# A change to a kernel

A Trainium2 kernel in raw Bass. Each change is traced through the code before it is run; then its result is given, and at the end why.

## The inputs

From the reference program:

~~~python
kernel_name = 'mk_decoder_postln_d2_seqx_r4_847a3f'
~~~

The reference program's inputs, by name, type and shape:

~~~text
x: float32 [16, 128, 512]
ctx_512: float32 [16, 128, 128]
L0_attn_wq: float32 [512, 512]
L0_attn_bq: float32 [512]
L0_attn_wk: float32 [128, 512]
L0_attn_bk: float32 [128]
L0_attn_wv: float32 [128, 512]
L0_attn_bv: float32 [128]
L0_attn_wo: float32 [512, 512]
L0_attn_bo: float32 [512]
L0_xattn_Wq: float32 [2048, 512]
L0_xattn_w_kc_q: float32 [16, 128, 384]
L0_xattn_w_kc_kv: float32 [16, 128, 128]
L0_xattn_W_qr: float32 [16, 384, 64]
L0_xattn_W_kr: float32 [16, 128, 64]
L0_xattn_Wo: float32 [512, 2048]
L0_ffn_w1: float32 [1408, 512]
L0_ffn_w2: float32 [1408, 512]
L0_ffn_w3: float32 [512, 1408]
L1_attn_Wqkv: float32 [512, 1536]
L1_attn_bqkv: float32 [1536]
L1_attn_Wout: float32 [512, 512]
L1_attn_bout: float32 [512]
L1_attn_slopes: float32 [16]
L1_xattn_Wq: float32 [512, 512]
L1_xattn_Wkv_expand: float32 [1024, 128]
L1_xattn_Wout: float32 [512, 512]
L1_ffn_gate_weight: float32 [8, 512]
L1_ffn_gate_up_weights: float32 [8, 704, 512]
L1_ffn_down_weights: float32 [8, 512, 352]
L1_ffn_shared_gate_up: float32 [1408, 512]
L1_ffn_shared_down: float32 [512, 704]
~~~

## The kernel

This version passes the check below. Parts that the changes do not touch are left out, as marked.

~~~python
import concourse.bass as bass
from concourse import mybir
from contextlib import ExitStack
F32 = mybir.dt.float32
F32R = mybir.dt.float32r
U32 = mybir.dt.uint32
ALU = mybir.AluOpType
ACT = mybir.ActivationFunctionType
AX = mybir.AxisListType.X
P = 128
B = 16
DM = 512
C = DM // P
GT = 4
G = B // GT
N = GT * P
H = 16
D = DM // H
# ... lines 19 to 41 left out
        self.S, self.xth, self.xtl, self.bank_of = S, xth, xtl, bank_of
        self.full, self.hi, self.lo = sem("xt_full"), sem("xt_hi"), sem("xt_lo")
    def on_pe(self, pe, t):
        S = self.S
# ... lines 46 to 82 left out
class Late:
    def __init__(self, S, sb, sem, rows):
        self.S, self.rows = S, rows
# ... lines 86 to 95 left out
    def on_dve_normalize(self, dve):
        for k, (st, row) in enumerate(zip(self.st, self.rows)):
            dve.wait_ge(self.rs, k + 1)
            x = self.S.X[:, row, :]
            dve.tensor_scalar(x, x, st.mv[:, 0:1], st.rs[:, 0:1], ALU.subtract, ALU.mult).then_inc(self.normed, 1)
# ... lines 101 to 115 left out
class Phase:
# ... lines 117 to 120 left out
    def sb(self, name, shape, dt=F32):
        return self.ctx.enter_context(self.nc.sbuf_tensor(f"{self.name}_{name}", shape, dt))
# ... lines 123 to 159 left out
def attention_phase(nc, S, kind, w):
# ... lines 161 to 163 left out
    soft = kind != "decay"
    bias = kind != "causal"
    scale = D ** -0.5
    NPP = 2 if soft else 4
    with Phase(nc, kind) as phase:
# ... lines 169 to 184 left out
        pt = sb("pt", [P, 2, H, P])
# ... lines 186 to 189 left out
        if soft:
            pr = sb("pr", [P, 2, 8, P])
            nb = sb("nb", [P, 2, 8])
            sums, rec = sb("sums", [P, 2, H]), sb("rec", [P, 2, H])
            spread = sb("spread", [P, DM])
            rts, on = sb("rts", [P, DM]), sb("on", [P, 2, DM])
            maskr, identr = sb("maskr", [P, P], F32R), sb("identr", [P, P], F32R)
# ... lines 197 to 201 left out
        if bias:
# ... lines 203 to 210 left out
        if kind == "decay":
            dec = sb("dec", [P, H, P])
# ... lines 213 to 219 left out
        else:
            ws = [pr[:, :, :, :].rearrange("p s h n -> p (s h n)"), pt[:, 1, :, :].rearrange("p h n -> p (h n)")]
            turn_q = pt[:, 1, 8:8 + C + 1, :]
# ... lines 223 to 232 left out
        s_full, max_done, exp_done = sem("s_full"), sem("max_done"), sem("exp_done")
        pt_full, pt_done, rec_done, spread_done = sem("pt_full"), sem("pt_done"), sem("rec_done"), sem("spread_done")
# ... lines 235 to 247 left out
        if soft:
# ... lines 249 to 257 left out
        for b in range(B + 2):
            for h in range(2):
                if b < B:
                    plan.append(("S", b, h))
                if soft and h == 0 and b >= 2:
# ... lines 263 to 271 left out
                if kind == "gqa" and b < B - GT and 2 * (b % GT) + h == 2 * GT - 1:
                    plan.append(("v", b // GT + 1, 1))
                if kind == "gqa" and b < B and (2 * b + h) % 8 in (2, 4, 6):
                    plan.append(("mag", b // GT, (2 * b + h) % 8 // 2 - 1))
                if soft:
                    if h == 0 and 1 <= b <= B:
                        plan += [("T", b - 1, 1), ("rec", b - 1, 0)]
                    if h == 0 and b >= 2:
                        plan.append(("out", b - 2, 0))
                    if h == 0 and 1 <= b <= B:
                        plan.append(("rt", b - 1, 0))
                    if kind == "gqa" and (b, h) == (GT, 0):
                        plan.append(("kr", 0, 0))
                    if h == 1 and b < B:
                        plan.append(("T", b, 0))
                    if h == 1 and 1 <= b <= B:
                        plan.append(("pv", b - 1, 0))
                elif 1 <= b <= B:
                    plan.append(("pv" if h == 0 else "out", b - 1, 0))
        act_plan = list(plan)
        for k, e in enumerate(act_plan):
            j = k
            while e[0] in ("x", "c", "nx", "nc") and act_plan[j - 1][0] in ("S", "lo"):
                act_plan[j], act_plan[j - 1] = act_plan[j - 1], act_plan[j]
                j -= 1
        banked = [e for e in plan if e[0] in ("x", "c", "q", "k", "v", "rt", "pv", "out", "nx", "nc", "nq", "nk", "nv")]
        place = {e: k for k, e in enumerate(banked)}
        by_act = [e for e in banked if e[0] == "rt" or kind == "decay" and e[0] == "k"]
        by_dve = [e for e in banked if e not in by_act]
        act_frees = {e: k + 1 for k, e in enumerate(by_act)}
        dve_frees = {e: k + 1 for k, e in enumerate(by_dve)}
        halved = [e for e in banked if e[0] in ("x", "c", "nx", "nc") or not soft and e[0] == "pv"]
        hi_of = {e: k + 1 for k, e in enumerate(halved)}
        def bank_of(e):
            return S.bank[8 - NPP + place[e] % NPP]
        def wait_freed(eng, e):
            if e in act_frees:
# ... lines 309 to 316 stand in the diff
        if bias:
            loads += [(bqk[:, :], w["bqk"]), (bvr[:, :], w["bv"]), (bor[:, :], w["bo"])]
        if kind == "gqa":
            loads += [(bsw[:, :], w["bqk_swapped"]), (brp[:, :, :], S.rope_cols)]
        if kind == "decay":
            loads += [(slp[:, :], w["slopes"])]
        n_loads = len(loads)
        blocks = ExitStack()
        block = blocks.enter_context(nc.Block())
        @block.sync
        def _(sp):
            for c in range(C if kind != "causal" else 0):
                sp.dma_start(ws[0][:, c * DM:(c + 1) * DM], w["q"][:, c, :]).then_inc(wq_in[c], 16)
            if kind == "causal":
                sp.dma_start(ws[1][:, :], w["o"].rearrange("p c n -> p (c n)")).then_inc(ws_in[1], 16)
                sp.dma_start(cs[:, :, :], S.ctx_dram).then_inc(x_in[0], 16)
            for p, (src, hi, lo) in enumerate(pieces):
                if p == 0 or kind == "causal":
                    continue
                if kind == "gqa" and p >= 2:
                    sp.wait_ge(ws_turned, C + p - 2)
                elif p == 2:
                    sp.wait_ge(wq_lo, C)
                elif p == 3:
                    sp.wait_ge(ws_lo, 1)
                n = src.shape[1] * src.shape[2]
                sp.dma_start(ws[p % 2][:, 0:n], src.rearrange("p c n -> p (c n)")).then_inc(ws_in[p % 2], 16)
                if kind == "gqa" and p >= 1:
                    sp.dma_start(S.X[:, p * GT:(p + 1) * GT, :], S.x_dram[:, p * GT:(p + 1) * GT, :]).then_inc(x_in[p], 16)
                if kind == "gqa" and p == 1:
                    for dst, src in loads:
                        sp.dma_start(dst, src).then_inc(const_in, 16)
                    for dst, src in S.tables:
                        sp.dma_start(dst[:, :], src).then_inc(S.loaded, 16)
            if kind == "gqa":
                sp.dma_start(S.ahead.kr, S.latent["kr"]).then_inc(kr_in, 16)
                sp.dma_start(S.ahead.kv[:, :, :], S.ctx_dram).then_inc(S.kv_in, 16)
                sp.dma_start(S.ahead.fold[0][:, :], S.latent["fold"][0]).then_inc(S.fold_in[0], 16)
                sp.wait_ge(kr_lo, 1)
                sp.dma_start(S.ahead.fold[1][:, :], S.latent["fold"][1]).then_inc(S.fold_in[1], 16)
                sp.wait_ge(S.loaded, 16 * len(S.tables))
            if kind == "decay":
                sp.wait_ge(zero_set, 1)
                with sp.Fori(0, SLOTS // P) as i:
                    for slots in (S.x_slots, S.y_slots):
                        rows = slots.rearrange("(i p) n -> i p n", p=P)[bass.ds(i, 1)].rearrange("o p n -> (o p) n")
                        sp.dma_start(rows, zeros[:, :]).then_inc(slots_zero, 16)
                sp.dma_start(S.s_slots.rearrange("(p i) n -> p (i n)", p=P), zeros[:, 0:TILES]).then_inc(slots_zero, 16)
                sp.wait_ge(slots_zero, 32 * (SLOTS // P) + 16)
                sp.dma_start(next_c, S.ctx_dram[:, 0:GT, :]).then_inc(next_c_in, 16)
                sp.wait_ge(pp_full, place[("v", G - 1, GT - 1)] + 1)
                sp.wait_ge(s_full, 2 * (B - GT))
                sp.dma_start(next_q, S.cross["q"].rearrange("p c n -> p (c n)")).then_inc(next_q_in, 16)
                for i, n in enumerate("kv"):
                    sp.dma_start(next_kv[:, i, :], S.cross[n].rearrange("p c n -> p (c n)")).then_inc(next_kv_in, 16)
        @block.gpsimd
        def _(pool):
            if kind == "decay":
                pool.memset(zeros[:, :], 0.0).then_inc(zero_set, 1)
            if kind == "causal":
                late.on_pool(pool)
            if bias:
                pool.wait_ge(const_in, 16 * n_loads)
            def bias_row(b, h):
                pool.wait_ge(pp_full, place[("x", b, h)] + 1)
                row = S.X[:, GT * b + h, :]
                pool.tensor_tensor(out=row, in0=row, in1=bor[:, :], op=ALU.add).then_inc(x_biased, 1)
            for k, (what, b, h) in enumerate(plan):
                if kind == "decay" and (what, b, h) == ("q", 0, 1):
                    late.on_pool(pool)
                if bias and (what, b, h) == ("S", 0, 0):
                    for _, g, i in [e for e in plan[:k] if e[0] == "x"]:
                        bias_row(g, i)
                if what == "x" and bias and k > plan.index(("S", 0, 0)):
                    bias_row(b, h)
                elif what == "rec":
                    pool.wait_ge(rec_done, b + 1)
                    if b >= 1:
                        pool.wait_ge(pp_full, place[("rt", b - 1, 0)] + 1)
                    by_head = rec[:, b % 2, :].rearrange("p (r j) -> p j r", j=4).unsqueeze(3).broadcast_to((P, 4, 4, D))
                    pool.tensor_copy(spread[:, :].rearrange("p (j r d) -> p j r d", r=4, d=D), by_head).then_inc(spread_done, 1)
                elif what == "out" and b < normed_here:
                    pool.wait_ge(ve_done, b + 1)
                    pool.tensor_tensor(out=st[b % 2].rs[:, :], in0=st[b % 2].ve[:, :], in1=S.mhalf[:, :],
                                       op=ALU.pow).then_inc(rs_done, 1)
        @block.scalar
        def _(act):
            ac = Chain(act, act_chain)
            if kind == "gqa":
                act.dma_start(turn_q, S.rope_turn).then_inc(turn_in, 16)
            else:
                for dst, src in loads:
                    act.dma_start(dst, src).then_inc(const_in, 16)
# ... lines 410 to 426 left out
            def constants():
                if soft:
                    if kind == "gqa":
                        act.wait_ge(S.loaded, 16 * len(S.tables))
                    act.activation(identr[:, :], S.ident[:, :], ACT.Copy).then_inc(const_hi, 1)
                    act.activation(maskr[:, :], (S.tril if kind == "gqa" else S.causal)[:, :], ACT.Copy).then_inc(const_hi, 1)
                if loads:
                    act.wait_ge(const_in, 16 * len(loads))
                if kind == "decay":
                    ac.link(act.activation(nslp[:, :], slp[:, :], ACT.Copy, scale=-1.0))
                    for r in range(4):
                        for j in range(4):
                            a = act.activation(dec[:, 4 * r + j, :], S.dist[:, :], ACT.Exp,
# ... lines 440 to 442 left out
                act.dma_start(tw[:, :, :, :], S.ternary[:, :, :, g * P:(g + 1) * P]).then_inc(tw_in, 16)
            if kind == "causal":
                constants()
            for e in act_plan:
                what, b, h = e
                if what in ("x", "c", "nx", "nc"):
                    act.wait_ge(pp_full, place[e] + 1)
                    dst = xgh[:, :, h * P:(h + 1) * P] if what in ("x", "nx") else four(cgh)
                    act.activation(dst, four(bank_of(e)), ACT.Copy).then_inc(pp_hi, 1)
                elif what == "nwq":
                    act.wait_ge(next_q_in, 16)
                    for c in range(C):
                        act.activation(wqh[:, c, :], next_q[:, c * DM:(c + 1) * DM], ACT.Copy).then_inc(next_q_hi, 1)
                elif what == "nwkv":
                    act.wait_ge(next_kv_in, 32)
                    for i, hi in enumerate((nkh, nvh)):
                        act.activation(hi[:, 0, :], next_kv[:, i, :], ACT.Copy).then_inc(next_kv_hi, 1)
                elif what == "wo":
                    act.wait_ge(ws_in[1], 16)
                    act.activation(flat(woh), ws[1], ACT.Copy).then_inc(ws_hi, 1)
                elif what in "qkv" and b == 0 and h == 0:
                    if what == "q":
                        split_q()
                        if kind == "gqa":
                            ternary_quarter(0)
                    split("qkv".index(what) + 1)
                    if what == "v":
                        constants()
                if what == "k" and e in act_frees:
                    act.wait_ge(pp_full, place[e] + 1)
                    act.activation(kt[:, b % 2, h, :], bank_of(e), ACT.Identity,
                                   bias=bqk[:, 4 + h:5 + h]).then_inc(free_a, 1)
                elif what == "S" and soft:
                    u = 2 * b + h
                    act.wait_ge(max_done, u + 1)
                    if u >= 2:
                        act.wait_ge(pt_full, u - 1)
# ... lines 480 to 487 stand in the diff
                        act.wait_ge(tw_in, 16 * (b + 1))
                    act.activation(tw[:, :, h, :], tw[:, :, h, :], ACT.Abs,
                                   accum_out=S.tern_part[:, 3 * b + h:3 * b + h + 1]).then_inc(tw_summed, 1)
                    if h == 2 and b < G - 1:
                        act.wait_ge(tw_summed, 3 * b + 3)
                        ternary_quarter(b + 1)
                elif what == "kr":
                    act.wait_ge(kr_in, 16)
                    act.activation(S.ahead.krh[:, :], S.ahead.kr, ACT.Copy).then_inc(kr_hi, 1)
                elif what == "rt":
                    act.wait_ge(pp_full, place[e] + 1)
                    act.activation(rts[:, :], bank_of(e), ACT.Copy).then_inc(free_a, 1)
                elif what == "pv":
                    if soft:
                        wait_freed(act, e)
                        act.activation(oth[:, b % 2, :], on[:, b % 2, :], ACT.Copy).then_inc(oth_done, 1)
                    else:
                        act.wait_ge(pp_full, place[e] + 1)
                        act.activation(oth[:, b % 2, :], bank_of(e), ACT.Copy).then_inc(pp_hi, 1)
        @block.vector
        def _(dve):
            ch = Chain(dve, dve_chain)
            def split(p):
                src, hi, lo = pieces[p]
                n = src.shape[1] * src.shape[2]
                dve.wait_ge(ws_hi, p)
                if kind == "gqa" and p == 1:
                    whole = S.bank[4]
                else:
                    dve.wait_ge(ws_in[p % 2], 16 * (p // 2 + p % 2))
                    whole = ws[p % 2][:, 0:n]
                dve.tensor_tensor(flat(lo), whole, f32(flat(hi)), ALU.subtract).then_inc(ws_lo, 1)
            def constants():
                if kind == "decay":
                    dve.wait_ge(const_hi, 1)
                    upper16 = S.upper[:, :].unsqueeze(1).broadcast_to((P, H, P))
                    ch.link(dve.tensor_tensor(dec[:, :, :], dec[:, :, :], upper16, ALU.mult))
            def normalize(b):
# ... lines 526 to 528 left out
                dve.tensor_scalar(row, row, s.mv[:, 0:1], s.rs[:, 0:1], ALU.subtract, ALU.mult).then_inc(x_normed, 1)
# ... lines 530 to 540 left out
            def biases():
                ch.link(dve.tensor_tensor(bt[:, :], bqk[:, :], brp[:, 0, :], ALU.mult))
                ch.link(dve.tensor_tensor(bsw[:, :], bsw[:, :], brp[:, 1, :], ALU.mult))
                ch.link(dve.tensor_tensor(bqk[:, :], bsw[:, :], bt[:, :], ALU.add))
            for e in plan:
# ... lines 546 to 575 left out
                bank = bank_of(e) if e in place else None
                if what == "nq":
                    dve.tensor_scalar(qt[:, 0, h, :], bank, scale, None, ALU.mult).then_inc(free_d, 1)
                elif what == "nk":
                    dve.tensor_copy(kt[:, 0, h, :], bank).then_inc(free_d, 1)
                elif what == "nv":
                    dve.tensor_copy(v[:, 0, h, :], bank).then_inc(free_d, 1)
                elif what in ("x", "c", "nx", "nc"):
                    dve.wait_ge(pp_hi, hi_of[e])
                    cols = slice(h * P, (h + 1) * P)
                    hi, lo = (xgh[:, :, cols], xgl[:, :, cols]) if what in ("x", "nx") else (four(cgh), four(cgl))
                    dve.tensor_tensor(lo, four(bank), f32(hi), ALU.subtract).then_inc(free_d, 1)
                elif what == "q":
                    dst = qt[:, b % 2, h, :]
                    if kind == "gqa":
                        a = dve.tensor_scalar(dst, bank, bqk[:, h:h + 1], scale, ALU.add, ALU.mult)
                    elif kind == "decay":
                        a = dve.tensor_scalar(dst, bank, bqk[:, h:h + 1], None, ALU.add)
                    else:
                        a = dve.tensor_scalar(dst, bank, scale, None, ALU.mult)
                    a.then_inc(free_d, 1)
                elif what == "k" and e in dve_frees:
                    dst = kt[:, b % 2, h, :]
                    if bias:
                        a = dve.tensor_scalar(dst, bank, bqk[:, 4 + h:5 + h], None, ALU.add)
                    else:
                        a = dve.tensor_copy(dst, bank)
                    a.then_inc(free_d, 1)
                elif what == "v" and kind == "gqa" and h == 0:
                    dve.tensor_scalar(vt[:, :], bank, bvr[:, 0:1], None, ALU.add).then_inc(free_d, 1)
                elif what == "v" and kind == "gqa":
                    dve.tensor_copy(v[:, b % 2, :, :], four(bank)).then_inc(free_d, 1)
                elif what == "v":
                    dst = v[:, b % 2, h, :]
                    if bias:
                        a = dve.tensor_tensor(dst, bank[:, 0:vw], bvr[:, :], ALU.add)
                    else:
                        a = dve.tensor_copy(dst, bank[:, 0:vw])
# ... lines 614 to 624 stand in the diff
                elif what == "T":
# ... lines 626 to 632 stand in the diff
                elif what == "pv" and soft:
                    dve.wait_ge(free_a, act_frees[("rt", b, 0)])
                    dve.tensor_tensor(on[:, b % 2, :], bank, rts[:, :], ALU.mult).then_inc(free_d, 1)
                elif what == "pv":
                    dve.wait_ge(pp_hi, hi_of[e])
                    dve.tensor_tensor(otl[:, b % 2, :], bank, f32(oth[:, b % 2, :]), ALU.subtract).then_inc(free_d, 1)
                elif what == "lo":
                    dve.wait_ge(oth_done, b + 1)
                    dve.tensor_tensor(otl[:, b % 2, :], on[:, b % 2, :], f32(oth[:, b % 2, :]),
                                      ALU.subtract).then_inc(otl_done, 1)
                elif what == "out":
                    row = S.X[:, b, :]
                    if bias:
                        dve.wait_ge(x_biased, b + 1)
                    dve.tensor_tensor(row, row, bank, ALU.add).then_inc(free_d, 1)
                    if b < normed_here:
                        dve.wait_ge(free_d, dve_frees[e])
                        norm_stats(dve, ch, row, st[b % 2], S).then_inc(ve_done, 1)
            if normed_here == B:
                normalize(B - 1)
        @block.tensor
        def _(pe):
            def turn_weights():
                pe.wait_ge(turn_in, 16)
                for c in range(C):
                    for j in range(C):
                        if c == 0:
                            pe.wait_ge(wq_in[j], 16)
                        m = pe.matmul(S.bank[c][:, j * P:(j + 1) * P], ws[0][:, j * DM + c * P:j * DM + (c + 1) * P],
                                      turn_q[:, j, :], start=True, stop=True)
                    m.then_inc(ws_turned, 1)
                pe.wait_ge(ws_in[1], 16)
                for c in range(C):
                    m = pe.matmul(S.bank[4][:, c * P:(c + 1) * P], ws[1][:, c * P:(c + 1) * P], turn_q[:, C, :],
                                  start=True, stop=True)
                m.then_inc(ws_turned, 1)
            if kind == "gqa":
                pe.wait_ge(S.ident_in, 16)
            for e in plan:
# ... lines 672 to 707 left out
                    for c in range(C):
                        m = pe.transpose(bank[:, c * P:(c + 1) * P], S.X[:, GT * b + h, c * P:(c + 1) * P], S.ident[:, :])
                elif what == "c":
                    if b == 1:
                        pe.wait_ge(x_in[0], 16)
                    for t in range(GT):
                        m = pe.transpose(bank[:, t * P:(t + 1) * P], cs[:, GT * b + t, :], S.ident[:, :])
                elif what in ("q", "k"):
                    if kind == "gqa" and e == ("q", 0, 0):
                        turn_weights()
                    if h == 0:
                        wait_freed(pe, ("c", b, 0) if what == "k" and kind == "causal" else ("x", b, GT - 1))
                        if b == 0 and what == "k":
                            pe.wait_ge(ws_lo, 1)
                    wh, wl = (wqh, wql) if what == "q" else (wkh, wkl)
                    src = [(cgh[:, :], cgl[:, :])] if what == "k" and kind == "causal" else \
                        [(xgh[:, c, :], xgl[:, c, :]) for c in range(C)]
                    for c, (xh, xl) in enumerate(src):
                        if b == 0 and h == 0 and what == "q":
                            pe.wait_ge(wq_lo, c + 1)
                        m = products(pe, bank, wh[:, c, cols], wl[:, c, cols], xh, xl, c == 0, c == len(src) - 1)
                elif what == "v" and kind == "gqa":
                    if h == 0:
                        if b == 0:
                            pe.wait_ge(ws_lo, 2)
                        for c in range(C):
                            m = products(pe, bank, wvh[:, c, :], wvl[:, c, :], xgh[:, c, :], xgl[:, c, :], c == 0, c == C - 1)
                    else:
                        wait_freed(pe, ("v", b, 0))
                        for t in range(GT):
                            m = pe.transpose(bank[:, t * P:(t + 1) * P], vt[:, t * P:(t + 1) * P], S.ident[:, :])
                elif what == "v":
                    if h == 0 and b == 0:
                        pe.wait_ge(ws_lo, 2)
                    src = [(cgh[:, cols], cgl[:, cols])] if kind == "causal" else \
                        [(xgh[:, c, cols], xgl[:, c, cols]) for c in range(C)]
                    for c, (xh, xl) in enumerate(src):
                        m = products(pe, bank[:, 0:vw], xh, xl, wvh[:, c, :], wvl[:, c, :], c == 0, c == len(src) - 1)
                elif what == "S":
                    if u == 0 and soft:
                        pe.wait_ge(const_hi, 2)
                    if u % 8 == 0 and not (kind == "causal" and b == 0):
                        wait_freed(pe, ("q", b // GT, C - 1))
                        wait_freed(pe, ("k", b // GT, nk - 1))
# ... lines 752 to 771 stand in the diff
                    if u >= 1:
                        pe.wait_ge(pt_done, u)
                    for c in range(8):
                        m = pe.transpose(S.bank[4 + c // 4][:, (c % 4) * P:(c % 4 + 1) * P], pr[:, h, c, :], S.ident[:, :])
                    m.then_inc(pt_full, 1)
                elif what == "rt":
                    pe.wait_ge(spread_done, b + 1)
                    for j in range(4):
                        m = pe.transpose(bank[:, j * P:(j + 1) * P], spread[:, j * P:(j + 1) * P], S.ident[:, :])
                elif what == "pv":
                    pe.wait_ge(pt_done, 2 * b + 2)
                    if not (kind == "causal" and b < GT):
                        wait_freed(pe, ("v", b // GT, 1 if kind == "gqa" else b % GT))
                    for j in range(1 if kind == "gqa" else 4):
                        for r in range(4):
                            if kind == "gqa":
                                dst, at, p = bank[D * r:D * r + D, :], r, pt[:, b % 2, 4 * r:4 * r + 4, :]
                            else:
                                dst, at, p = bank[D * r:D * r + D, j * P:(j + 1) * P], 4 * j + r, pt[:, b % 2, 4 * r + j, :]
                            m = pe.matmul(dst, v[:, b // GT % 2, b % GT, at * D:at * D + D], p, start=True, stop=True)
                elif what == "out":
                    if soft:
                        pe.wait_ge(otl_done, b + 1)
                    else:
                        wait_freed(pe, ("pv", b, 0))
                    if b == 0:
                        pe.wait_ge(ws_lo, 1 if kind == "causal" else 3)
                    for j in range(C):
                        cols = slice(j * P, (j + 1) * P)
                        m = products(pe, bank, oth[:, b % 2, cols], otl[:, b % 2, cols], woh[:, j, :], wol[:, j, :],
                                     j == 0, j == C - 1)
                if e in place:
                    m.then_inc(pp_full, 1)
        blocks.close()
def latent_phase(nc, S, w):
    T = XH // 2
    GB = 2
# ... lines 809 to 811 left out
    with Phase(nc, "latent") as phase:
# ... lines 813 to 821 left out
        pr, pt = sb("pr", [P, 8, P]), sb("pt", [P, 8, P])
        cth, ctl = sb("cth", [P, 2, N], F32R), sb("ctl", [P, 2, N], F32R)
        fm = sb("fm", [P, 2, XR])
        nb, sums, rec = sb("nb", [P, 8]), sb("sums", [P, 8]), sb("rec", [P, 8])
# ... lines 826 to 831 left out
        t1, t2 = pt[:, 0:4, :], pt[:, 4:8, :]
        turned = {("fv", 0, 0): [(0, 2)], ("q", 0, 0): [(2, 6)], ("q", 0, 1): [(6, 10), (10, 14)], ("fv", 9, 0): [(14, 16)]}
        turns = [rows for part in turned.values() for rows in part]
# ... lines 835 to 838 left out
        s_full, max_done, exp_done, p_norm = sem("s_full"), sem("max_done"), sem("exp_done"), sem("p_norm")
        pt_full, pt_done, out_done, y_free = sem("pt_full"), sem("pt_done"), sem("out_done"), sem("y_free")
        ct_full, ct_hi, ct_lo = sem("ct_full"), sem("ct_hi"), sem("ct_lo")
        ve_done, rs_done, dve_chain = sem("ve_done"), sem("rs_done"), sem("dve_chain")
        heads = lambda g: [("c", g, 0), ("x", g, 0), ("x", g, 1)]
# ... lines 844 to 848 left out
        first = heads(0)[1:] + folds(0) + heads(0)[:1] + folds(1) + ks(0, 0, 1, 2, 3) + folds(2, 3) + qs(0, 0) + folds(4, 5, 6, 7) + qs(0, 1) + folds(8)
        fill = {0: (folds(9, 10), folds(11) + qs(0, 2)),
                1: (folds(12, 13), folds(14, 15) + qs(0, 3)),
                2: (heads(1)[:2], heads(1)[2:] + qs(1, 0)),
                3: (ks(1, 0) + qs(1, 1) + ks(1, 1), qs(1, 2))}
        for g in range(2, NG):
            k = 4 * (g - 1)
            fill |= {k: (heads(g)[:2], heads(g)[2:]), k + 1: (qs(g, 0), ks(g, 0, 1)),
                     k + 2: (qs(g, 1), qs(g, 2)), k + 3: (ks(g, 2, 3), qs(g, 3))}
        fill[4] = (ks(1, 2, 3) + qs(1, 3), heads(2)[:2])
        fill[5] = (heads(2)[2:] + qs(2, 0), ks(2, 0, 1))
        plan = list(first)
        for k in range(len(units) + 2):
# ... lines 862 to 866 left out
            if k < 2:
# ... lines 868 to 874 left out
                continue
# ... lines 876 to 912 left out
        def pair(i):
            return S.psum[:, 2 * i:2 * i + 2, :].rearrange("p a (j n) -> p (a j) n", n=P)
# ... lines 915 to 968 left out
        def _(act):
            act.dma_start(kvr[:, :, :], S.kv_rope).then_inc(kvr_in, 16)
            for e in plan:
# ... lines 972 to 985 left out
                elif what in ("E0", "E1"):
                    u = turn[(b, i)]
                    x = int(what == "E1")
                    if x == 0:
                        act.wait_ge(max_done, u + 1)
                        if u:
                            act.wait_ge(pt_full, u)
                    for j in range(4):
                        c = 4 * x + j
                        a = act.activation(pr[:, c, :], S.bank[x][:, j * P:(j + 1) * P], ACT.Exp,
                                           bias=nb[:, c:c + 1], accum_out=sums[:, c:c + 1])
                    if x:
                        a.then_inc(exp_done, 1)
                elif what == "T":
# ... lines 1000 to 1003 left out
                    act.activation(pt[:, :, :], pair(1), ACT.Copy).then_inc(pt_done, 1)
        @block.vector
        def _(dve):
            ch = Chain(dve, dve_chain)
            def rotate(lo, hi):
                n = hi - lo
                rows, a1, a2 = kv[:, lo:hi, :], t1[:, 0:n, :], t2[:, 0:n, :]
                for s in range(2):
                    to, fro = (slice(k * (P // 2), (k + 1) * (P // 2)) for k in (s, 1 - s))
                    sn = kvr[:, 1, to].unsqueeze(1).broadcast_to((P, n, P // 2))
                    a = dve.tensor_tensor(a1[:, :, to], rows[:, :, fro], sn, ALU.mult)
                ch.link(a)
                ch.link(dve.tensor_tensor(a2, rows, kvr[:, 0, :].unsqueeze(1).broadcast_to((P, n, P)), ALU.mult))
                dve.tensor_tensor(rows, a1, a2, ALU.add).then_inc(kv_rot, 1)
            def normalize(k, b):
# ... lines 1019 to 1021 left out
                dve.tensor_scalar(row, row, s.mv[:, 0:1], s.rs[:, 0:1], ALU.subtract, ALU.mult)
            for e in plan:
# ... lines 1024 to 1026 left out
                for rows in turned.get(e, ()):
# ... lines 1028 to 1046 left out
                elif what in ("q", "k"):
                    dst = (qt if what == "q" else kt)[:, b % 2, 2 * i:2 * i + 2, :]
                    dve.wait_ge(pp_full, place[e] + 1)
                    dve.tensor_copy(dst, S.bank[bank_no[e]].rearrange("p (t n) -> p t n", n=NT)).then_inc(free_d, 1)
                elif what == "S":
                    dve.wait_ge(s_full, turn[(b, i)] + 1)
                    dve.tensor_reduce(nb[:, :], pair(0), AX, ALU.max, negate=True).then_inc(max_done, 1)
                elif what == "N":
                    dve.wait_ge(exp_done, turn[(b, i)] + 1)
                    ch.link(dve.reciprocal(rec[:, :], sums[:, :]))
                    dve.tensor_tensor(pr[:, :, :], pr[:, :, :], rec[:, :].unsqueeze(2).broadcast_to((P, 8, P)),
                                      ALU.mult).then_inc(p_norm, 1)
# ... lines 1059 to 1069 left out
        def _(pe):
            for e in plan:
# ... lines 1072 to 1118 left out
                elif what == "S":
                    u = turn[(b, i)]
                    if u:
                        pe.wait_ge(exp_done, u)
# ... lines 1123 to 1133 left out
                    m.then_inc(s_full, 1)
                elif what == "T":
# ... lines 1136 to 1142 left out
                    for c in range(8):
                        m = pe.transpose(S.bank[2 + c // 4][:, (c % 4) * P:(c % 4 + 1) * P], pr[:, c, :], S.ident[:, :])
                    m.then_inc(pt_full, 1)
                elif what in ("ct0", "ct1"):
                    x = int(what == "ct1")
                    pe.wait_ge(pt_done, turn[(b, i)] + 1)
                    pe.matmul(S.bank[2 + x], kv[:, b, :], pt[:, 4 * x:4 * x + 4, :].rearrange("p j t -> p (j t)"),
# ... lines 1150 to 1166 left out
def ternary_ffn_phase(nc, S, w):
    J = NF0
    with Phase(nc, "ternary") as phase:
# ... lines 1170 to 1240 left out
        def _(dve):
            ch = Chain(dve, dve_chain)
            dve.tensor_reduce(tot[:, :], S.tern_part[:, :].rearrange("p (g m) -> p m g", m=3), AX,
                              ALU.add).then_inc(summed, 1)
            dve.wait_ge(total, 1)
            for m in range(3):
                for s in range(2):
                    sign = 0.5 if s == 0 else -0.5
                    dve.tensor_scalar(thr[:, m, s:s + 1], yb[0][:, m:m + 1], sign / (F0 * DM), sign * 1e-8,
                                      ALU.mult, ALU.add).then_inc(thr_done, 1)
# ... lines 1251 to 1261 left out
            def normalize(g, i):
                row = S.X[:, g * GT + i, :]
                dve.wait_ge(rs_done, g * GT + (i + 1))
                dve.tensor_scalar(row, row, st[i].mv[:, 0:1], st[i].rs[:, 0:1], ALU.subtract, ALU.mult)
            def body(g, first):
                if not first:
                    ch.turn(0, g - 1, 2 * GT)
                for j in range(J + 1):
# ... lines 1270 to 1274 left out
                    if j < J:
# ... lines 1276 to 1279 left out
                        dve.tensor_tensor(hf[:, j % 2, :], sg[:, j % 2, :], up[j % 2][:, :], ALU.mult).then_inc(hf_done, 1)
# ... lines 1281 to 1301 left out
        def _(pe):
# ... lines 1303 to 1308 left out
            def body(g, first):
                toks = bass.ds(g * N, N)
                def ups(dst, m, j):
                    if first:
                        pe.wait_ge(quant, 3 * j + m + 1)
                    for c in range(C):
                        for n, x in enumerate((xth, xtl)):
                            a = pe.matmul(dst[:, :], wq[:, j, m, c * P:(c + 1) * P], x[:, c, toks],
# ... lines 1317 to 1350 left out
def shared_ffn_phase(nc, S, w):
# ... lines 1352 to 1360 left out
    with Phase(nc, "shared") as phase:
# ... lines 1362 to 1375 left out
        before, past = scratch[:, 0, :], scratch[:, :, :].rearrange("p a n -> p (a n)")[:, 0:TILES * E].rearrange("p (i e) -> p i e", e=E)
# ... lines 1377 to 1447 left out
        def _(act):
# ... lines 1449 to 1454 left out
            act.activation(ex[:, :, :], lg[:, :, :], ACT.Exp).then_inc(ex_done, 1)
# ... lines 1456 to 1481 left out
        def _(dve):
# ... lines 1483 to 1497 left out
            b8 = lambda t: t.unsqueeze(2).broadcast_to((P, B, E))
            by_tile = yb[2].rearrange("p (i g e) -> p g i e", i=GT, e=D)[:, :, :, 0:E]
            rc.link(dve.tensor_copy(lg[:, :, :].rearrange("p (g i) e -> p g i e", i=GT), by_tile))
            rc.link(dve.tensor_reduce(mx[:, :], lg[:, :, :], AX, ALU.max))
            dve.tensor_tensor(lg[:, :, :], lg[:, :, :], b8(mx[:, :]), ALU.subtract).then_inc(diff_done, 1)
            dve.wait_ge(ex_done, 1)
            rc.link(dve.tensor_reduce(mx[:, :], ex[:, :, :], AX, ALU.add))
            rc.link(dve.reciprocal(rec[:, :], mx[:, :]))
            rc.link(dve.tensor_tensor(ex[:, :, :], ex[:, :, :], b8(rec[:, :]), ALU.mult))
# ... lines 1507 to 1513 left out
            io = S.iota[:, :].unsqueeze(1).broadcast_to((P, B, E))
            for dst, op in ((low, ALU.min), (high, ALU.max)):
                a = dve.tensor_tensor(dst[:, :], ixf[:, :, 0], ixf[:, :, 1], op)
            rc.link(a)
            for dst, first in ((eq, low), (lg, high)):
                a = dve.tensor_tensor(dst[:, :, :], io, b8(first[:, :]), ALU.is_equal)
# ... lines 1520 to 1522 left out
            dve.tensor_reduce(count[:, :], given[:, :, :].rearrange("p t e -> p e t"), AX, ALU.add).then_inc(given_done, 1)
            weighed = (m8, given_ex)
            for dst, own in zip(weighed, (eq, lg)):
                a = dve.tensor_tensor(dst[:, :, :], ex[:, :, :], own[:, :, :], ALU.mult)
            rc.link(a)
            for k, dst in enumerate(weighed):
                dve.tensor_reduce(S.score[:, k * B:(k + 1) * B], dst[:, :, :], AX, ALU.add)
            low_part(0, CUT, C, 0)
            def positions():
                dve.wait_ge(route_in, 16)
                steps = route[:, 0:MOST].unsqueeze(1).broadcast_to((P, E, MOST))
# ... lines 1534 to 1536 left out
                rc.link(dve.tensor_tensor(pairs[:, :, :], end[:, :].unsqueeze(2).broadcast_to((P, E, MOST)), steps, ALU.is_gt))
                rc.link(dve.tensor_reduce(tiles[:, :], pairs[:, :, :], AX, ALU.add))
                rc.link(dve.tensor_tensor(pairs[:, :, 0:E], earlier, tiles[:, :].unsqueeze(1).broadcast_to((P, E, E)), ALU.mult))
                rc.link(dve.tensor_reduce(start[:, :], pairs[:, :, 0:E], AX, ALU.add))
                rc.link(dve.tensor_scalar(start[:, E - 1:E], tiles[:, E - 1:E], -1.0, float(TILES), ALU.mult, ALU.add))
                rc.link(dve.scalar_tensor_tensor(out=slot[:, :, :], in0=start[:, :].unsqueeze(1).broadcast_to((P, B, E)),
                                                 scalar=float(SN), in1=yb[0][:, 0:B * E].rearrange("p (t e) -> p t e", e=E),
                                                 op0=ALU.mult, op1=ALU.add))
                for k, own in ((0, eq), (1, lg)):
                    a = dve.tensor_tensor(own[:, :, :], own[:, :, :], slot[:, :, :], ALU.mult)
                rc.link(a)
                for k, own in ((0, eq), (1, lg)):
                    a = dve.tensor_reduce(posf[:, k, :], own[:, :, :], AX, ALU.add)
                rc.link(a)
                dve.tensor_copy(S.pos[:, :], posf[:, :, :].rearrange("p k t -> p (k t)")).then_inc(slots_done, 1)
            def owners():
                rc.link(dve.tensor_tensor(end[:, :], start[:, :], tiles[:, :], ALU.add))
                tile_ids = route[:, MOST + E * E:MOST + E * E + TILES]
                rc.link(dve.tensor_tensor(past[:, :, :], tile_ids.unsqueeze(2).broadcast_to((P, TILES, E)),
                                          end[:, :].unsqueeze(1).broadcast_to((P, TILES, E)), ALU.is_ge))
                rc.link(dve.tensor_reduce(owner[:, :], past[:, :, :], AX, ALU.add))
                rc.link(dve.tensor_scalar(owner[:, :], owner[:, :], E - 1.0, None, ALU.min))
                for k in range(2):
                    a = dve.tensor_scalar(turns[:, k, :], owner[:, :], 3.0 * k + 3.0, -3.0, ALU.is_ge, ALU.mult)
# ... lines 1561 to 1567 left out
            def body(s, last):
                if s == 1:
                    low_part(0, [0, WE], 0, B_DONE)
                for m in halves(dve, s):
                    t = m * Q
                    def sums(gg):
# ... lines 1574 to 1579 left out
                    for q in range(Q + 1):
# ... lines 1581 to 1586 left out
                        if q == J + 1:
                            sums(0)
                        if q < Q:
# ... lines 1590 to 1598 left out
                            dve.tensor_tensor(hf[r, q % 2, :], sg[r, q % 2, :], risen[r, :], ALU.mult).then_inc(hf_done, 1)
# ... lines 1600 to 1603 left out
                        if q == Q:
                            sums(1)
            over_experts(dve, body)
        @block.tensor
        def _(pe):
# ... lines 1609 to 1625 left out
            pe.matmul(yb[3], scratch[:, 0, :], S.ident[:, 0:1].broadcast_to((P, N)), start=True, stop=False)
# ... lines 1627 to 1629 left out
            def ranks():
                pe.wait_ge(given_done, 1)
                pe.matmul(yb[0][:, 0:B * E], before[:, :], given[:, :, :].rearrange("p t e -> p (t e)"), start=True, stop=False)
                for t in range(B - 1):
                    n = B - 1 - t
                    pe.matmul(yb[0][:, (t + 1) * E:B * E].rearrange("p (t e) -> p t e", e=E), S.ones_f[:, :],
                              given[:, t:t + 1, :].broadcast_to((P, n, E)), start=False, stop=t == B - 2)
                pe.matmul(yb[1][:, 0:E], S.ones_f[:, :], count[:, :], start=True, stop=True).then_inc(ranked, 1)
            def ups(dst, s, col, toks, first=False):
                for c in range(C):
                    if first:
                        pe.wait_ge(w_lo, c + 1)
                    m = products(pe, dst, up_w(weh, s, c, col), up_w(wel, s, c, col),
# ... lines 1643 to 1689 left out
def expert_ffn_phase(nc, S, w):
# ... lines 1691 to 1697 left out
    with Phase(nc, "expert") as phase:
# ... lines 1699 to 1756 left out
        def _(pool):
# ... lines 1758 to 1787 left out
            def norm(k):
                lo, hi = sets[k]
                pool.wait_ge(ve_done, k + 1)
                pool.tensor_tensor(out=rs[:, lo:hi], in0=ve[:, lo:hi], in1=S.mhalf[:, :].broadcast_to((P, hi - lo)),
# ... lines 1792 to 1804 left out
        def _(act):
# ... lines 1806 to 1831 left out
            for k, (lo, hi) in enumerate(sets):
                act.wait_ge(shift_done, k + 1)
                for t in range(lo, hi):
                    act.activation(S.X[:, t, :], S.X[:, t, :], ACT.Identity, scale=rs[:, t:t + 1],
                                   bias=shift[:, t:t + 1]).then_inc(x_done, 1)
        @block.vector
        def _(dve):
# ... lines 1839 to 1844 left out
            for i in range(TILES):
# ... lines 1846 to 1849 left out
                dve.tensor_tensor(hf[:, i % 2, :], sg[:, i % 2, :], up[i % 2][:, 0:F1], ALU.mult).then_inc(hf_done, 1)
# ... lines 1851 to 1860 left out
            def shifts(k):
                lo, hi = sets[k]
                dve.wait_ge(rs_done, k + 1)
                dve.scalar_tensor_tensor(out=shift[:, lo:hi], in0=mv[:, lo:hi, 0], scalar=-1.0, in1=rs[:, lo:hi],
                                         op0=ALU.mult, op1=ALU.mult).then_inc(shift_done, 1)
# ... lines 1866 to 1885 left out
        def _(pe):
# ... lines 1887 to 1900 left out
            def ups(dst, i, ring, col):
                for c in range(C):
                    at = c * 2 * F1 + col
                    m = products(pe, dst[:, 0:F1], xgh[:, i % 2, c, :], xgl[:, i % 2, c, :],
# ... lines 1905 to 1941 left out
def build(nc, a, out, phases=6):
    with ExitStack() as ctx:
        S = Shared()
        def sb(n, shape, dt=F32):
            return ctx.enter_context(nc.sbuf_tensor(n, shape, dt))
        S.psum = ctx.enter_context(nc.psum_tensor("banks", [P, 8, N], F32))
        S.bank = [S.psum[:, i, :] for i in range(8)]
        S.X = sb("X", [P, B, DM])
        S.ident, S.ones_f = sb("ident", [P, P]), sb("ones_f", [P, P])
        S.mhalf, S.iota = sb("mhalf", [P, 1]), sb("iota", [P, E])
        S.warm = sb("warm", [P, 1])
        S.tern_part = sb("tern_part", [P, 3 * G])
        S.dist = sb("dist", [P, P])
        S.x_dram = a[""]["x"].rearrange("b p n -> p b n")
        S.ctx_dram = a[""]["ctx"].rearrange("b p n -> p b n")
        S.out_dram = out.rearrange("b p n -> p b n")
        S.x_slots, S.y_slots = (nc.dram_tensor(n, (SLOTS, DM), F32).ap() for n in ("x_slots", "y_slots"))
        S.pos, S.free_at = sb("pos", [P, 2 * B], U32), sb("free_at", [P, E], U32)
        S.landed_at = sb("landed_at", [P, E], U32)
        S.s_slots = nc.dram_tensor("s_slots", (SLOTS, 1), F32).ap()
        S.ring, S.owner1 = sb("ring", [P, TILES], U32), sb("owner1", [P, TILES], U32)
        S.score = sb("score", [P, 2 * B])
        S.ternary = a["ternary"]["w"]
        S.rope_turn, S.rope_cols, S.kv_rope = a[""]["rope_turn"], a[""]["rope_cols"], a[""]["kv_rope"]
        S.latent = a["latent"]
        masks = ctx.enter_context(ExitStack())
        S.tril, S.upper, S.causal = (masks.enter_context(nc.sbuf_tensor(n, [P, P], F32)) for n in ("tril", "upper", "causal"))
        loaded, S.ones_set = ctx.enter_context(nc.semaphore("tables_in")), ctx.enter_context(nc.semaphore("ones_set"))
        S.x0_in = [ctx.enter_context(nc.semaphore(f"x0_in{i}")) for i in range(GT)]
        S.fold_in = [ctx.enter_context(nc.semaphore(f"fold_in{i}")) for i in range(2)]
        S.loaded, S.ident_in, S.kv_in = loaded, ctx.enter_context(nc.semaphore("ident_in")), ctx.enter_context(nc.semaphore("kv_in"))
        ahead = ctx.enter_context(ExitStack())
        S.ahead = Ahead(ahead, nc)
        S.tables = [(S.tril, a[""]["tril"]), (S.upper, a[""]["upper"]), (S.causal, a[""]["causal"]), (S.dist, a[""]["dist"]), (S.iota, a[""]["iota"])]
        with nc.Block() as block:
# ... lines 1977 to 1981 left out
            def _(act):
                act.dma_start(S.ident[:, :], a[""]["ident"]).then_inc(S.ident_in, 16)
                act.wait_ge(S.ones_set, 2)
                act.activation(S.warm[:, :], S.mhalf[:, :], ACT.Exp).then_inc(S.ones_set, 1)
# ... lines 1986 to 1999 left out
        S.pair, S.cross = Pair(pair, nc), a["cross1"]
# ... lines 2001 to 2022 left out
def layouts(i):
# ... lines 2024 to 2026 left out
    def rows(t):
        return np.ascontiguousarray(np.broadcast_to(t.reshape(1, -1), (P, t.size)))
# ... lines 2029 to 2072 left out
def tables():
# ... lines 2074 to 2087 left out
    turned = np.zeros((P, DM + P), f)
    turned[n % P, n] = qk[0]
    turned[(n ^ (D // 2)) % P, n] = qk[1]
# ... lines 2091 to 2093 left out
    earlier = np.arange(E)[:, None] > np.arange(E)[None, :]
    route = np.tile(np.concatenate([np.arange(MOST) * SN, earlier.reshape(-1), np.arange(TILES)]), (P, 1))
    o = {"expert.route": route, "ident": np.eye(P), "tril": np.where(d >= 0, 1.0, 0.0), "upper": np.where(d <= 0, 1.0, 0.0),
         "causal": np.where(d >= 0, 0.0, -1e38), "dist": np.maximum(-d, 0), "iota": np.tile(np.arange(E), (P, 1)),
         "rope_turn": turned.reshape(P, C + 1, P), "rope_cols": cols,
# ... lines 2099 to 2114 left out
~~~

## The check

Each version is built for the chip and then run in the instruction-level simulator with its race detector on. The run must end, and the outputs must be finite and agree with the reference within bounds. A version can fail by a data race, a semaphore race, a deadlock, NaN or inf, wrong values, a read of memory that it has not written, or a refusal by the build. The simulator fills memory that was never written with NaN and refuses most reads of bytes that still belong to an earlier tile. The race detector takes semaphore waits and drains, with what follows from them, as order. Queue order serves between TensorE's matmuls and transposes, except in the row-tile case below; on another engine it does not order a compute instruction's write after an earlier compute instruction's read, whatever the distance. It also counts as data races, when nothing orders them, two engines on one PSUM bank and 32-partition quadrant, reads included; two matmuls from different row tiles of one tiling mode into one bank and quadrant; and two Pool instructions in which different Q7 cores both read or both write the same 16 partitions, the cores being counted from each operand's start partition. A wait on an engine's compute instruction covers its earlier compute instructions. Most reads of SBUF or PSUM bytes last written under another tensor's name are refused, padding included.

## Change 1, to the kernel above

~~~diff
--- before.py
+++ after.py
@@ -309,8 +309,12 @@
                 eng.wait_ge(free_a, act_frees[e])
             else:
                 eng.wait_ge(free_d, dve_frees[e])
-        def unit_banks(h):
-            return S.psum[:, 2 * h:2 * h + 2, :].rearrange("p a (j n) -> p (a j) n", n=P)
+        def unit_scores(h):
+            return S.psum[:, 0:4, h * 2 * P:(h + 1) * 2 * P]
+        def by_strip(heads, h):
+            return heads.rearrange("p (r j) n -> p r j n", j=4)[:, :, 2 * h:2 * h + 2, :]
+        def score_of(h, r, i):
+            return S.bank[r][:, (2 * h + i) * P:(2 * h + i + 1) * P]
         def tokens(b):
             return slice((b % GT) * P, (b % GT + 1) * P)
         loads = []
@@ -480,8 +484,10 @@
                     elif kind == "gqa":
                         act.wait_ge(ws_lo, 2)
                     for c in range(8):
-                        a = act.activation(pr[:, h, c, :], S.bank[2 * h + c // 4][:, (c % 4) * P:(c % 4 + 1) * P], ACT.Exp,
-                                           bias=nb[:, h, c:c + 1], accum_out=sums[:, b % 2, 8 * h + c:8 * h + c + 1])
+                        r, i = c // 2, c % 2
+                        head = 4 * r + 2 * h + i
+                        a = act.activation(pr[:, h, c, :], score_of(h, r, i), ACT.Exp,
+                                           bias=nb[:, h, c:c + 1], accum_out=sums[:, b % 2, head:head + 1])
                     a.then_inc(exp_done, 1)
                 elif what == "mag":
                     if h == 0:
@@ -614,11 +620,13 @@
                     a.then_inc(free_d, 1)
                 elif what == "S" and soft:
                     dve.wait_ge(s_full, u + 1)
-                    dve.tensor_reduce(nb[:, h, :], unit_banks(h), AX, ALU.max, negate=True).then_inc(max_done, 1)
+                    dve.tensor_reduce(nb[:, h, :].rearrange("p (r j) -> p r j", j=2),
+                                      unit_scores(h).rearrange("p r (j n) -> p r j n", n=P), AX, ALU.max,
+                                      negate=True).then_inc(max_done, 1)
                 elif what == "S":
                     dve.wait_ge(s_full, u + 1)
-                    dve.tensor_tensor(pt[:, b % 2, 8 * h:8 * h + 8, :], unit_banks(h), dec[:, 8 * h:8 * h + 8, :],
-                                      ALU.mult).then_inc(pt_done, 1)
+                    dve.tensor_tensor(by_strip(pt[:, b % 2, :, :], h), unit_scores(h).rearrange("p r (j n) -> p r j n", n=P),
+                                      by_strip(dec[:, :, :], h), ALU.mult).then_inc(pt_done, 1)
                 elif what == "kr":
                     dve.wait_ge(kr_hi, 1)
                     dve.tensor_tensor(S.ahead.krl[:, :], S.ahead.kr, f32(S.ahead.krh[:, :]), ALU.subtract).then_inc(kr_lo, 1)
@@ -626,7 +634,8 @@
                     dve.wait_ge(pt_full, u + 1)
                     if kind == "gqa" and u == 2:
                         dve.wait_ge(ws_lo, 3)
-                    dve.tensor_copy(pt[:, b % 2, 8 * h:8 * h + 8, :], unit_banks(2)).then_inc(pt_done, 1)
+                    turned = S.psum[:, 4:6, :].rearrange("p a (r j n) -> p (a r) j n", j=2, n=P)
+                    dve.tensor_copy(by_strip(pt[:, b % 2, :, :], h), turned).then_inc(pt_done, 1)
                 elif what == "rec":
                     dve.wait_ge(exp_done, 2 * b + 2)
                     dve.reciprocal(rec[:, b % 2, :], sums[:, b % 2, :]).then_inc(rec_done, 1)
@@ -752,20 +761,19 @@
                     if u >= 2:
                         pe.wait_ge(exp_done if soft else pt_done, u - 1)
                     if soft:
-                        for x in range(2):
-                            pe.matmul(S.bank[2 * h + x], identr[:, :], maskr[:, :].unsqueeze(1).broadcast_to((P, 4, P)),
-                                      start=True, stop=False)
-                    for j in range(4):
-                        for x in range(2):
-                            r = 2 * h + x
+                        for r in range(4):
+                            pe.matmul(S.bank[r][:, h * 2 * P:(h + 1) * 2 * P], identr[:, :],
+                                      maskr[:, :].unsqueeze(1).broadcast_to((P, 2, P)), start=True, stop=False)
+                    for i in range(2):
+                        for r in range(4):
+                            j = 2 * h + i
                             rows = slice(D * r, D * r + D)
                             q = qt[rows, b // GT % 2, j, tokens(b)]
                             k = kt[rows, b // GT % 2, j if nk > 1 else 0, tokens(b)]
-                            dst = S.bank[r][:, j * P:(j + 1) * P]
                             if soft:
-                                m = pe.matmul(dst, q, k, start=False, stop=j == 3)
+                                m = pe.matmul(score_of(h, r, i), q, k, start=False, stop=i == 1)
                             else:
-                                m = pe.matmul(dst, k, q, start=True, stop=True)
+                                m = pe.matmul(score_of(h, r, i), k, q, start=True, stop=True)
                     m.then_inc(s_full, 1)
                 elif what == "T":
                     pe.wait_ge(exp_done, u + 1)
~~~

### Trace

1. The diff, hunk by hunk.
- Hunk 1: `unit_banks(h)` (banks 2h, 2h+1 whole) is replaced by `unit_scores(h)` (banks 0 to 3, columns 256h to 256h+255), `by_strip` (heads 4r+2h, 4r+2h+1) and `score_of(h, r, i)` (bank r, column block 2h+i).
- Hunk 2: the ScalarE Exp reads `score_of(h, c//2, c%2)`, writes `pr[:, h, c, :]`, and accumulates into `sums` at `head = 4r+2h+i`. Waits on `max_done`, `pt_full`, `ws_lo` stay.
- Hunk 3: the VectorE max (soft) and the decay multiply read `unit_scores(h)`; they write `nb[:, h, :]` and `by_strip(pt)`. Semaphores `s_full`, `max_done`, `pt_done` stay.
- Hunk 4: the "T" copy reads banks 4 and 5 as [P, 4, 2, P] and writes `by_strip(pt[:, b % 2], h)`.
- Hunk 5: TensorE issues four mask matmuls of 256 columns into banks 0 to 3, then eight score matmuls into `score_of(h, r, i)`. The wait `pe.wait_ge(exp_done if soft else pt_done, u - 1)` stays.

2. Are all uses of `unit_banks` gone? The printed uses were the max, the decay multiply and the "T" copy, and all three are rewritten. `latent_phase` uses its own `pair(i)`. Lines left out are not judged.

3. Do the head indices agree? Before, bank r, block j held head 4r+j, and c at unit h meant head 8h+c. After, `j = 2 * h + i` and bank r, block j still hold head 4r+j.
- h=0: c=0..7 gives heads 0, 1, 4, 5, 8, 9, 12, 13. h=1 gives 2, 3, 6, 7, 10, 11, 14, 15.
- `nb[:, h, :]` viewed as (r j) with j=2 puts (r, i) at c=2r+i, which is what `bias=nb[:, h, c:c + 1]` reads with `r, i = c // 2, c % 2`.
- The transpose puts `pr[:, h, c, :]` into bank 4+c//4, block c%4. In `turned`, a=c//4, inner r=(c%4)//2, j=c%2, so (a r)=c//2. The element lands at head 4(c//2)+2h+c%2 of `pt`, which is the head "pv" reads as `pt[:, b % 2, 4 * r + j, :]`.
- `sums` gets all 16 heads across h=0 and h=1 before `dve.wait_ge(exp_done, 2 * b + 2)`. `dec` is written as `dec[:, 4 * r + j, :]` and read through the same `by_strip`.
The arithmetic is the same as before.

4. Are the operands legal? The max input is [P, 4, 2, 128] from PSUM in fp32, one PSUM input; `nb` view is [P, 4, 2]. The decay multiply has one PSUM input and one SBUF input, each [P, 4, 2, 128]. Each mask matmul writes 256 columns of one bank, and each score matmul 128. No buffer is added, so space is unchanged. Nothing here points to a refusal.

5. Do the written-bits survive? The Trainium skill, "PSUM — Partial Sum Buffer", states that a start matmul clears the bits of the whole bank on the quadrants it writes, leaving data alone. For u=1, the mask matmul with `start=True` into bank 0, columns 256 to 511, clears the bits of columns 0 to 255. Unit 0's group there closed with `stop=i == 1` earlier on the same engine. The mask sets the bits on columns 256 to 511, and the `start=False` matmuls add there. The sums are right.

6. Row tiles on TensorE: bank r receives score matmuls only from `rows = slice(D * r, D * r + D)`, for both h. One bank, one row tile, so the rule on different row tiles is not touched. The mask matmul is a full 128-row matmul, another tiling mode.

7. What keeps TensorE out of a bank that another engine is reading? The only printed guard is `if u >= 2: pe.wait_ge(exp_done if soft else pt_done, u - 1)`, with u=2b+h. It says units 0 to u-2 are read. Before the change unit u-1 sat in the other two banks, so this was enough. After the change unit u-1 sits in the same banks 0 to 3, all 128 partitions, in the other column half. The same skill page says two engines on one bank and quadrant collide even at disjoint columns, and the check counts this as a data race. The question is whether another wait covers unit u-1.

8. First trip, soft kinds, b=0. TensorE order: ("S",0,0), the entries between, ("S",0,1), ("T",0,0).
- ("S",0,0) ends with `m.then_inc(s_full, 1)`, so `s_full`=1.
- VectorE passes `dve.wait_ge(s_full, u + 1)` and reads banks 0 to 3, columns 0 to 255; `max_done`=1. ScalarE passes `act.wait_ge(max_done, u + 1)` and reads the same banks.
- ("S",0,1) has u=1: `u >= 2` is false, `u == 0` is false, `u % 8 == 0` is false. It writes banks 0 to 3, columns 256 to 511, with no wait of its own.
- The first TensorE wait on `exp_done` is `pe.wait_ge(exp_done, u + 1)` in ("T",0,0), placed by `if h == 1 and b < B` after ("S",0,1).
The fill entries at plan lines 263 to 271 and TensorE lines 672 to 707 are left out. A `wait_freed` there waits on `free_d` or `free_a`. It can cover a VectorE max. `free_a` in soft kinds comes only from "rt" entries, and none exists at b=0. No printed line orders the Exp reads of unit 0 against the writes of unit 1.

9. Middle trip, b=5. TensorE order: ("S",5,0) u=10, ("T",4,1), ("out",3,0), ("rt",4,0), ("S",5,1) u=11, ("T",5,0), ("pv",4,0).
- u=11 waits `exp_done` ≥ 10: units 0 to 9. ("T",4,1) waited the same value. Unit 10's Exp would make it 11, and no printed wait asks for that.
- ("out",3,0) waits `otl_done` ≥ 4, which follows `oth_done` from ("pv",3,0) on ScalarE. That entry stands at b=4, h=1, before ("S",5,0), so it covers Exp up to unit 9 only.
- ("rt",4,0) waits `spread_done` ≥ 5, after `rec_done` 5, after `exp_done` ≥ 10. Again unit 9.
- u=12 waits `exp_done` ≥ 11; the earlier ("T",5,0) waited 11; ("pv",4,0) waits `pt_done` ≥ 10. Unit 11's Exp reads of banks 0 to 3 are unordered against unit 12's mask matmuls.
The conflict repeats on every unit.

10. Last trip, b=15, u=31: the wait is `exp_done` ≥ 30, while ScalarE may still read unit 30. The same gap stands.

11. A second pair: VectorE's max of unit u+1 waits only on `s_full` ≥ u+2, and ScalarE's Exp of unit u reads the same four banks. Two readers on one bank and quadrant count as a race too. Before the change these two sat in different banks.

12. Decay kind: u=1 has no wait, and u≥2 waits `pt_done` ≥ u-1, so unit u-1's multiply reads banks 0 to 3 as TensorE writes them, unless a `free_d` wait between happens to cover it. At b≥1 "pv" waits `pt_done` ≥ 2(b-1)+2, which is below unit 2b's count of 2b+1.

13. Semaphores: no increment or wait is added, moved or removed, so counts match the passing version and no deadlock or semaphore race arises. The halves of `pt` written by "T" are still read after `pe.wait_ge(pt_done, 2 * b + 2)`. For gqa, the staging `ws[1]` lies in `pt[:, 1]`, and the guard `ws_lo` ≥ 3 at u=2 precedes any write there.

14. Weighing: values, shapes, written-bits and counts hold. The fault is the sharing of banks 0 to 3 by consecutive units under a wait made for alternating bank pairs. It rests on missing order, not on timing, so the detector should meet it on any schedule, at unit 1 of the first attention phase: TensorE writing a bank that VectorE or ScalarE reads for unit 0. The forecast is a data race in the form of a PSUM bank conflict.

Verdict before the run: it fails with a data race (chance of passing: 3 in 100).

### Result

The version failed with a data race.

~~~text
PsumBankConflict: PSUM bank conflict (core 0): PE WRITE(banks) and the earlier DVE READ(banks) both use PSUM bank 0, partitions 0-31, and nothing orders them: the earlier instruction is DVE instruction #26 and engine PE is only synchronized with DVE instructions through #25.
Prior Instruction I-743 : DVE TensorReduce wait:S[gqa_s_full]>=1 out=[dt.float32@gqa_nb_set:[[16, 128], [1, 8]]] in=[dt.float32@banks_set:[[4096, 128], [512, 4], [128, 2], [1, 128]]] op=AluOpType.max axis=AxisListType.X negate=True  update:S[gqa_max_done]++1
Current Instruction I-1434 :  PE Matmult out=[dt.float32@banks_set+256:[[4096, 128], [1, 256]]] in=[dt.float32r@gqa_maskr_set:[[128, 128], [0, 2], [1, 128]], dt.float32r@gqa_identr_set:[[128, 128], [1, 128]]] start_tensor_calc=True stop_tensor_calc=False tile_size=(128, 128) tile_position=(0, 0) 
~~~

## Trying a fix

Steps 7 and 8 found it: DVE #26 is unit 0's max; the PE Matmult at banks+256 is unit 1's mask, synchronized only through #25. Each unit must wait for its predecessor's readers, and ScalarE must not move later x or c entries ahead of unit 0's Exp.

~~~diff
--- before.py
+++ after.py
@@ -292,5 +292,5 @@
         for k, e in enumerate(act_plan):
             j = k
-            while e[0] in ("x", "c", "nx", "nc") and act_plan[j - 1][0] in ("S", "lo"):
+            while e[0] in ("x", "c", "nx", "nc") and act_plan[j - 1][0] in ("S", "lo") and act_plan[j - 1] != ("S", 0, 0):
                 act_plan[j], act_plan[j - 1] = act_plan[j - 1], act_plan[j]
                 j -= 1
@@ -759,6 +759,6 @@
                         wait_freed(pe, ("q", b // GT, C - 1))
                         wait_freed(pe, ("k", b // GT, nk - 1))
-                    if u >= 2:
-                        pe.wait_ge(exp_done if soft else pt_done, u - 1)
+                    if u >= 1:
+                        pe.wait_ge(exp_done if soft else pt_done, u)
                     if soft:
                         for r in range(4):
~~~

Exp u-1 follows its max, so waiting for `exp_done` ≥ u covers both readers, and `s_full` carries that order to the next max; decay gets the same from `pt_done`. The new risk is a deadlock: at b=0 a later "x" could move ahead of both Exps while PE waits for the first. Stopping at ("S", 0, 0) prevents it. Left-out plan entries remain the main doubt. Chance of passing: 85 in 100.

The patched version passed the check.

The run confirms that waiting for unit u-1's readers satisfies the check; the patched version was not run on a chip. The patch cures the fault and keeps one strip per bank, but gives up the overlap of a unit's scores with the previous unit's reads. The cause's "must not move" guesses at left-out plan lines: the reorder hunk was not tested alone, and it also holds back any x or c entries between the two units, which could safely pass unit 0's Exp.

## Why change 1 failed

The rule is in the message and in the Trainium skill, "PSUM — Partial Sum Buffer": two engines on one bank and quadrant collide even at disjoint columns. Before the change `unit_banks(h)` protected these lines, since unit u-1 lay in the other bank pair. That page says a chip raises `PSUM_COLLISION` and colliding reads mostly return wrong data, so a chip would be harmed when the two overlap.

The trace in hindsight. Step 7 decided it: the `u - 1` wait fits alternating bank pairs only. Step 8 placed the gap at unit 1.

Step 8 left open whether a `wait_freed` in left-out lines covers the VectorE max, and leaned on the Exp reads. The message settles it: the max of unit 0 is not covered, and it is the pair reported. Step 14's "first attention phase" rested on left-out lines; the message names gqa. Step 9's "The conflict repeats on every unit" went further than the printed lines: left-out fill entries and their bank waits could order some later units, and the run shows only unit 1.

The conflicts of steps 9 to 12 were never reported by themselves, since the failing run stopped at unit 1. The patched version orders them too: step 11's max of unit u+1 follows the Exp of unit u through `exp_done`, TensorE and `s_full`.

To carry over. When a change moves consecutive units from separate PSUM banks into column halves of the same banks, recheck every wait that let one unit stay in flight. Two engines need order per bank and quadrant, not per address.
